# A change to a kernel

A Trainium2 kernel in raw Bass. Each change is traced through the code before it is run; then its result is given, and at the end why.

## The inputs

From the reference program:

~~~python
kernel_name = 'mk_adaln_ffn_d2_seqx_r4_dd6d52'
~~~

The reference program's inputs, by name, type and shape:

~~~text
x: float32 [128, 64, 1024]
cond_128: float32 [128, 128]
fside_S_0: float32 [64]
L0_cond_W0: float32 [128, 128]
L0_cond_b0: float32 [128]
L0_cond_W1: float32 [128, 128]
L0_cond_b1: float32 [128]
L0_cond_W2: float32 [128, 8]
L0_cond_b2: float32 [8]
L0_cond_weight: float32 [8, 64, 64, 1]
L0_cond_bias_k: float32 [8, 64]
L0_ffn_A: float32 [1024, 128]
L0_ffn_B: float32 [1024, 128]
L0_ffn_bias: float32 [1024]
L1_cond_weight: float32 [64, 16, 9]
L1_cond_c_weight: float32 [64, 128]
L1_ffn_W_up: float32 [1024, 1024]
L1_ffn_gate_w: float32 [4, 1024]
L1_ffn_expert_bias: float32 [4]
L1_ffn_lora_A: float32 [4, 8, 1024]
L1_ffn_lora_B: float32 [4, 1024, 8]
~~~

## The kernel

This version passes the check below. Lines that stand in the diff are not repeated here, as marked.

~~~python
import concourse.bass as bass
from concourse import mybir
from contextlib import ExitStack
NB = 128
C = 64
L = 1024
RK = 128
E = 4
R = 8
NG = 4
NS = 32
WC = 36 + L
CH = [(0, 380), (380, 344), (724, 336)]
OFF = [36, 0, 0]
NA = [43, 43, 42]
A0 = [0, 43, 86]
XR = 5
YR = 3
def adaln_ffn(nc, x, cond, fside, W0, b0, W1, b1, W2, b2, wk, bias_k, A, B, fbias,
              cw, ccw, Wup, gate, ebias, loA, loB, out):
    fp32 = mybir.dt.float32
    f32r = mybir.dt.float32r
    ALU = mybir.AluOpType
# ... lines 24 to 29 stand in the diff
    tapD = nc.dram_tensor("tap_scratch", (C, 16, 24), fp32, kind="Internal").ap()
    ctx = ExitStack()
    with ctx:
        place = {"": (nc.sbuf_base + 31) // 32 * 32}
        def sb(name, shape, dt=fp32):
            size = 4
            for n in shape[1:]:
                size *= n
            place[name] = place[""]
            place[""] += (size + 31) // 32 * 32
            assert place[""] <= nc.sbuf_usable_end
            return nc.alloc_sbuf_tensor_at(name, shape, dt, offset=place[name])
        def over(name, base, shape, start=0):
            return nc.alloc_sbuf_tensor_at(name, shape, fp32, offset=place[base] + 4 * start)
        Wh = sb("Wh", [128, 8, WC], f32r)
        Wl = sb("Wl", [128, 8, WC], f32r)
        Ah = sb("Ah", [128, 8, 128], f32r)
        Al = sb("Al", [128, 8, 128], f32r)
        Bh = sb("Bh", [128, 8, RK], f32r)
        Bl = sb("Bl", [128, 8, RK], f32r)
        Th = sb("Th", [128, NG, 2, 8, 16], f32r)
        Tl = sb("Tl", [128, NG, 2, 8, 16], f32r)
        Ls = sb("Ls", [96, L], f32r)
        biasb = sb("biasb", [128, L])
        ident = sb("ident", [128, 128])
        cb = sb("cb", [128, NB, NG])
        csB = sb("csB", [128, 1])
        ebb = sb("ebb", [128, E])
        wts = sb("wts", [128, E])
# ... lines 59 to 77 stand in the diff
        sc = sb("sc", [128, E])
        m2 = sb("m2", [128, 1])
        zm = sb("zm", [128, E * R])
        zs = sb("zs", [128, 96])
        zst = sb("zst", [96, 128], f32r)
        O = [ctx.enter_context(nc.psum_tensor(f"O{i}", [128, 512], fp32)) for i in range(3)]
        F = [ctx.enter_context(nc.psum_tensor(f"F{i}", [128, 512], fp32)) for i in range(5)]
        P = O + F
        queues = {e: [] for e in ("pe", "act", "dve", "pool", "sp")}
        sems, counts = {}, {}
        def do(engine, emit, after=(), sem=None, by=1):
            queues[engine].append((emit, [a for a in after if a], sem, by))
            if sem is None:
                return None
            if sem not in sems:
                sems[sem] = ctx.enter_context(nc.semaphore(sem))
                counts[sem] = 0
            counts[sem] += by
            return sem, counts[sem]
        def play(engine, eng):
            known = {}
            for emit, after, sem, by in queues[engine]:
                for name, value in after:
                    if known.get(name, 0) < value:
                        eng.wait_ge(sems[name], value)
                        known[name] = value
                ins = emit(eng)
                if sem is not None:
                    ins.then_inc(sems[sem], by)
        def load(dst, src, after=(), sem="d_set"):
            return do("sp", lambda e: e.dma_start(dst, src), after, sem, 16)
        def seq(*emits):
            def go(e):
                for f in emits:
                    last = f(e)
                return last
            return go
        def flat(t, n):
            return t[:, :, :].bitcast(fp32).rearrange("p a b -> p (a b)")[:, 0:n]
        xflat = xin[:, :, :].rearrange("p a b -> p (a b)")
        cnd = xflat[:, 0:128]
        W0s = xflat[:, 128:256]
        W1s = xflat[:, 256:384]
        W2s = xflat[:, 384:392]
        b2s = xflat[:, 392:400]
        b0s = xflat[:, 400:401]
        b1s = xflat[:, 401:402]
        fsc = xflat[:, 404:408]
        cwn = xflat[0:64, 512:640]
        bks = xflat[0:8, 640:704]
        condT = xflat[:, 768:896]
        h1 = xflat[:, 896:1024]
        h2 = xflat[:, 1024:1152]
        att = xflat[:, 1152:1160]
        atn = xflat[:, 1160:1168]
        nmx = xflat[:, 1168:1169]
        ssum = xflat[:, 1169:1170]
        rs = xflat[:, 1170:1171]
        ones = xflat[:, 1171:1172]
        attT = xflat[0:8, 1184:1312]
        ccT = xflat[:, 1312:1376]
        agbs = xflat[:, 1408:1472]
        wks = x1[:, :, :, :].rearrange("p a b c -> p (a b c)")[0:8, 0:4096]
        aggS = over("aggS", "yh", [128, C, 32])
        aggS2 = over("aggS2", "yl", [128, C, 32])
        taps = over("taps", "xTl", [64, 16, 24])
        tapn = over("tapn", "xTl", [64, 16, 9], 384)
        cwX = over("cwX", "xTl", [128, NG, 8, 16], 1024)
        Uw = over("Uw", "xTh", [128, C, 16])
        Braw = over("Braw", "Xlo", [128, 8, RK])
        Araw = over("Araw", "Xlo", [128, 8, RK], 1024)
        LBr = over("LBr", "Xhi", [128, 8, E, R])
        LB3 = over("LB3", "Xhi", [128, 8, 3, E * R], 256)
        Graw = over("Graw", "Xhi", [36, L], 1024)
        do("pool", lambda e: e.memset(ident[:, :], 0.0), sem="g_id")
        d_id = do("pool", lambda e: e.affine_select(out=ident[:, :], in_=ident[:, :], compare_op=ALU.not_equal,
                                                    fill=1.0, base=0, pattern=[[-1, 128]], channel_multiplier=1),
                  [("g_id", 1)], "g_id")
        for i in range(E):
            do("pool", lambda e, i=i: e.memset(wts[:, i:i + 1], float(E - i)))
        do("pool", lambda e: e.memset(agg[:, :, :], 0.0), sem="g_agg0")
        d_on = do("pool", lambda e: e.memset(ones, 1.0), sem="g_id")
        d_tap0 = do("pool", lambda e: e.memset(taps[:, :, :], 0.0), sem="g_id")
        lc = load(cnd, cond, sem="d_cnd")
        load(W0s, W0, sem="d_mlp")
        load(b0s, b0.rearrange("(p a) -> p a", a=1), sem="d_mlp")
        load(W1s, W1, sem="d_mlp")
        load(b1s, b1.rearrange("(p a) -> p a", a=1), sem="d_mlp")
# ... lines 166 to 172 stand in the diff
        load(cwn, ccw, sem="d_cc")
        for r in range(8):
            lcc = do("sp", lambda e, r=r: e.dma_start(fsc[16 * r:16 * r + 16, :], fside.rearrange("(g o) -> o g", o=16), allow_slow_non_contiguous=True), (), "d_cc", 16)
        load(biasb[:, :], fbias.rearrange("(a n) -> a n", a=1).broadcast_to([128, L]), sem="d_lo")
        load(ebb[:, :], ebias.rearrange("(a n) -> a n", a=1).broadcast_to([128, E]), sem="d_lo")
        load(Graw[0:4, :], gate, sem="d_lo")
        load(Graw[4:36, :], loA.rearrange("e r h -> (e r) h"), sem="d_lo")
        for e_ in range(E):
            llo = load(LBr[:, :, e_, :], loB[e_].rearrange("(m p) r -> p m r", p=128), sem="d_lo")
        for k in range(9):
            vt = do("dve", lambda e, k=k: e.tensor_copy(taps[:, :, 15 - k:16 - k], tapn[:, :, k:k + 1]),
                    [lt, d_tap0], "v_tap")
        st = do("sp", lambda e: e.dma_start(tapD, taps[:, :, :]), [vt], "d_tapw", 16)
        for r in range(8):
            lu = load(Uw[r::8, :, :], tapD[:, :, 7 - r:23 - r].rearrange("o i m -> i o m"), [st], "d_tapr")
        for blk in range(2):
            src = Uw[:, :, 8 - 8 * blk:16 - 8 * blk].rearrange("p (g o) r -> p g r o", g=NG)
            t_h = [do("dve", lambda e, g=g, blk=blk, src=src: e.tensor_copy(Th[:, g, blk], src[:, g]), [lu], "v_set")
                   for g in range(NG)]
            for g in range(NG):
                t_set = do("dve", lambda e, g=g, blk=blk, src=src: e.tensor_tensor(
                    Tl[:, g, blk], src[:, g], Th[:, g, blk].bitcast(fp32), ALU.subtract), [t_h[g]], "v_set")
        pc = do("pe", lambda e: e.transpose(F[4][:, 0:128], cnd, ident[:, :]), [lc, d_id], "p_set")
        ac = do("act", lambda e: e.activation(condT, F[4][:, 0:128], ACT.Copy), [pc], "a_set")
        p1 = do("pe", lambda e: e.matmul(F[4][:, 128:256], W0s, condT, start=True, stop=True), [ac, lm], "p_set")
        a1 = do("act", lambda e: e.activation(h1, F[4][:, 128:256], ACT.Gelu, bias=b0s), [p1], "a_set")
        p2 = do("pe", lambda e: e.matmul(F[4][:, 256:384], W1s, h1, start=True, stop=True), [a1], "p_set")
        a2 = do("act", lambda e: e.activation(h2, F[4][:, 256:384], ACT.Gelu, bias=b1s), [p2], "a_set")
        p3 = do("pe", lambda e: e.matmul(F[4][:, 384:392], h2, W2s, start=True, stop=True), [a2], "p_set")
        w1 = do("dve", lambda e: e.tensor_tensor(att, F[4][:, 384:392], b2s, ALU.add), [p3, lm], "v_set")
        w2 = do("dve", lambda e: e.tensor_reduce(nmx, att, AX.X, ALU.max, negate=True), [w1], "v_set")
        a3 = do("act", lambda e: e.activation(atn, att, ACT.Exp, bias=nmx, accum_out=ssum), [w2], "a_set")
        w3 = do("dve", lambda e: e.reciprocal(rs, ssum), [a3], "v_set")
        w4 = do("dve", lambda e: e.tensor_scalar(att, atn, rs, None, ALU.mult), [w3, a3], "v_set")
        p4 = do("pe", lambda e: e.transpose(F[3][0:8, 0:128], att, ident[:, :]), [w4], "p_set")
        w5 = do("dve", lambda e: e.tensor_copy(attT, F[3][0:8, 0:128]), [p4], "v_set")
        last = [None] * 8
        for c in range(8):
            pg = do("pe", lambda e, c=c: e.matmul(P[c % 4][:, :], attT, wks[:, 512 * c:512 * c + 512],
                                                  start=True, stop=True), [w5, lk, last[c - 4] if c >= 4 else None], "p_set")
            dst = (aggS, aggS2)[c // 4][:, :, 8 * (c % 4):8 * (c % 4) + 8]
            last[c] = do("dve", lambda e, c=c, dst=dst: e.tensor_copy(
                dst.rearrange("p i o -> p o i"), P[c % 4][:, :].rearrange("p (o i) -> p o i", o=8)), [pg], "v_set")
        pb = do("pe", lambda e: e.matmul(F[4][:, 0:64], attT, bks, start=True, stop=True), [w5, lk], "p_set")
        vb = do("dve", lambda e: e.tensor_copy(agbs, F[4][:, 0:64]), [pb], "v_set")
        for h in range(2):
            do("sp", lambda e, h=h: e.dma_start(aggD[:, :, 32 * h:32 * h + 32],
                                                (aggS, aggS2)[h][:, :, :]), [last[4 * h + 3]], "d_agw", 16)
        d_agw = do("sp", lambda e: e.dma_start(agbD, agbs), [vb], "d_agw", 16)
        b_h = do("act", lambda e: e.activation(Bh[:, :, :], Braw[:, :, :], ACT.Copy), [lab], "a_set")
        b_l = do("dve", lambda e: e.tensor_tensor(Bl[:, :, :], Braw[:, :, :], Bh[:, :, :].bitcast(fp32), ALU.subtract), [b_h], "v_set")
        pcs = do("pe", seq(*[lambda e, c=c: e.matmul(F[3][:, 0:1], Braw[:, c, :], ones, start=c == 0, stop=c == 7)
                             for c in range(8)]), [lab, d_on, w5], "p_set")
        csb = do("dve", lambda e: e.tensor_copy(csB[:, :], F[3][:, 0:1]), [pcs], "v_set")
        for h in range(2):
            pa = do("pe", seq(*[lambda e, h=h, c=c: e.transpose(F[h][:, 128 * c:128 * c + 128], Araw[:, 4 * h + c, :], ident[:, :])
                                for c in range(4)]), [lab, last[7], d_id], "p_set")
            ah = do("act", lambda e, h=h: e.activation(Ah[:, 4 * h:4 * h + 4, :].rearrange("p a b -> p (a b)"), F[h][:, :], ACT.Copy),
                    [pa], "a_set")
            al = do("dve", lambda e, h=h: e.tensor_tensor(Al[:, 4 * h:4 * h + 4, :].rearrange("p a b -> p (a b)"), F[h][:, :],
                                                          Ah[:, 4 * h:4 * h + 4, :].rearrange("p a b -> p (a b)").bitcast(fp32),
                                                          ALU.subtract), [ah], "v_set")
        pcc = do("pe", lambda e: e.transpose(F[4][:, 64:128], cwn, ident[0:64, 0:64]), [lcc, vb], "p_set")
        acc = do("dve", lambda e: e.tensor_copy(ccT, F[4][:, 64:128]), [pcc], "v_set")
        for g in range(NG):
            vx = do("dve", lambda e, g=g: e.tensor_copy(cwX[:, g], ccT[:, 16 * g:16 * g + 16].unsqueeze(1).broadcast_to([128, 8, 16])),
                    [acc], "v_set")
        for g in range(NG):
            pcb = do("pe", lambda e, g=g: e.matmul(F[2][:, 128 * g:128 * g + 128], cwX[:, g].rearrange("p r o -> p (r o)"), condT,
                                                   start=True, stop=True), [vx, ac], "p_set")
        for g in range(NG):
            vcb = do("dve", lambda e, g=g: e.tensor_scalar(cb[:, :, g], F[2][:, 128 * g:128 * g + 128], fsc[:, g:g + 1], None, ALU.add),
                     [pcb, lcc], "v_set")
        LB2 = LBr[:, :, :, :].rearrange("p m e r -> p m (e r)")
        for t in range(2):
            l_h = do("dve", lambda e, t=t: e.tensor_copy(LB3[:, :, t, :].bitcast(f32r), LB2), [llo], "v_set")
        l_l = do("dve", lambda e: e.tensor_tensor(LB3[:, :, 2, :].bitcast(f32r), LB2, LB3[:, :, 0, :], ALU.subtract), [l_h], "v_set")
        for h in range(2):
            pl = do("pe", seq(*[lambda e, h=h, m=m: e.transpose(F[h][0:96, 128 * m:128 * m + 128],
# ... lines 252 to 293 stand in the diff
                src = aggD[4 * s + b:4 * s + b + 3:2].rearrange("q c o -> c q o")
# ... lines 295 to 331 stand in the diff
        def slot(s, q):
            return (2 * s + q) % XR
        def unit_xb(s, q):
            t = 2 * s + q
            xs = xin[:, q, :].rearrange("p (a c) -> p c a", c=8)
            bs = biasb[:, :].rearrange("p (a c) -> p c a", c=8)
            o = x1[:, slot(s, q)]
            for h in range(2):
                dst = o[:, 4:8, 0:128] if h == 0 else o[:, 0:4, 1:129]
                T["xb", s, q] = do("pool", lambda e, h=h, dst=dst: e.tensor_tensor(dst, xs[:, 4 * h:4 * h + 4, :], bs[:, 4 * h:4 * h + 4, :], ALU.add),
                                   [T["x", s], g_(("f", t - XR, 2)), g_(("rx", (t - XR) // 2, (t - XR) % 2)), zp1, zp2, llo], "g_xb")
        def unit_o(s, i):
            q, h = i // 2, i % 2
            ms = []
            for n_, (w, m) in enumerate(((vh, Ah), (vh, Al), (vl, Ah))):
# ... lines 347 to 364 stand in the diff
            T["xs", s] = do("dve", lambda e: e.tensor_tensor(Xlo[:, :, :, :], Xlo[:, :, :, :].bitcast(fp32),
                                                            Xhi[:, :, :, :].bitcast(fp32), ALU.subtract), [T["xs1", s]], "v_xs")
        def unit_c(s, g):
            ms = []
            for blk in range(2):
                for n_, (w, m) in enumerate(((Th, Xhi), (Tl, Xhi), (Th, Xlo))):
# ... lines 371 to 394 stand in the diff
            ms = []
# ... lines 396 to 402 stand in the diff
            a = do("dve", lambda e: e.tensor_tensor(lg[:, :], O[0][:, 0:4], ebb[:, :], ALU.add), [T["cc", t, 0]], "v_z")
            a = do("dve", lambda e: e.reduce_max(mx[:, :], lg[:, :], AX.X), [a], "v_z")
            a = do("dve", lambda e: e.scalar_tensor_tensor(out=sc[:, :], in0=lg[:, :], scalar=mx[:, 0:1], in1=wts[:, :],
                                                           op0=ALU.is_equal, op1=ALU.mult), [a, d_on], "v_z")
            a = do("dve", lambda e: e.reduce_max(m2[:, :], sc[:, :], AX.X), [a], "v_z")
            a = do("dve", lambda e: e.scalar_tensor_tensor(
                out=zm[:, :].rearrange("p (e r) -> p e r", e=E), in0=sc[:, :].unsqueeze(2).broadcast_to([128, E, R]),
                scalar=m2[:, 0:1], in1=z, op0=ALU.is_equal, op1=ALU.mult), [a], "v_z")
            zz = zs[:, :].rearrange("p (t n) -> p t n", t=3)
            a = do("dve", lambda e: e.tensor_copy(zz[:, 0::2, :].bitcast(f32r), zm[:, :].unsqueeze(1).broadcast_to([128, 2, 32])),
                   [a, g_(("zt", t - 1))], "v_z")
            T["zc", t] = do("dve", lambda e: e.tensor_tensor(zz[:, 1, :].bitcast(f32r), zm[:, :], zz[:, 0, :], ALU.subtract), [a], "v_z")
        def unit_zt(t):
            T["zt", t] = do("pe", lambda e: e.transpose(O[2][0:96, 0:128], zs[:, :], ident[:, :]), [T["zc", t], g_(("f", t - 1, 2))], "p_zt")
            T["zst", t] = do("act", lambda e: e.activation(zst[:, :], O[2][0:96, 0:128], ACT.Copy), [T["zt", t], g_(("dl", t - 1, 2))], "a_zt")
        def unit_dl(t, c):
            n0, w_ = 8 * A0[c], 8 * NA[c]
            T["dl", t, c] = do("pe", lambda e: e.matmul(O[c][:, OFF[c]:OFF[c] + w_], zst[:, :], Ls[:, n0:n0 + w_], start=False, stop=True,
                                                        skip_group_check=True), [T["zst", t], l_s], "p_dl")
        def unit_f(t, c):
            n0, na = 8 * A0[c], NA[c]
            src = O[c][:, OFF[c]:OFF[c] + 8 * na].rearrange("p (a c) -> p a c", c=8)
            dst = osb[:, n0:n0 + 8 * na].rearrange("p (a c) -> p a c", c=8)
            xs = x1[:, t % XR].rearrange("p r j -> p j r")
            do("dve", lambda e: e.tensor_tensor(dst[:, :, 0:4], src[:, :, 0:4], xs[:, A0[c]:A0[c] + na, 4:8], ALU.add),
               [T["dl", t, c], g_(("st", t - 1)), T["x1", t // 2, 2 * (t % 2) + 1]])
            T["f", t, c] = do("dve", lambda e: e.tensor_tensor(dst[:, :, 4:8], src[:, :, 4:8], xs[:, A0[c] + 1:A0[c] + 1 + na, 0:4], ALU.add),
                              (), "v_f")
            if c == 2:
                T["st", t] = do("sp", lambda e: e.dma_start(out_v[t], osb[:, :]), [T["f", t, 2]], "d_st", 16)
        hooks = {}
        def hook(n_, fn, *a):
            hooks.setdefault(n_, []).append((fn, a))
        for q in range(2):
            hook(24 * q + 7, "zc", q)
            hook(24 * q + 14, "zt", q)
# ... lines 439 to 448 stand in the diff
            sa, sb_ = it + 2, it + 1
            for n_ in range(48):
                if it >= 0:
                    step_c(2 * it + n_ // 24, n_ % 24 // 8, n_ % 8)
                for name, a in hooks.get(n_, ()):
# ... lines 454 to 460 stand in the diff
                                load_x(sa + 1)
# ... lines 462 to 468 stand in the diff
                            unit_zc(t)
                        elif name == "zt":
                            unit_zt(t)
                        else:
                            unit_dl(t, a[1])
                            unit_f(t, a[1])
        do("sp", lambda e: e.nop(), [("d_st", 16 * 2 * NS), ("d_agw", 48), ("d_tapw", 16)])
        block = ctx.enter_context(nc.Block())
        @block.sync
        def _(eng):
            play("sp", eng)
        @block.gpsimd
        def _(eng):
            play("pool", eng)
        @block.scalar
        def _(eng):
            play("act", eng)
        @block.vector
        def _(eng):
            play("dve", eng)
        @block.tensor
# ... lines 490 to 500 stand in the diff
        'L1_ffn_W_up', 'L1_ffn_gate_w', 'L1_ffn_expert_bias', 'L1_ffn_lora_A', 'L1_ffn_lora_B']
def kernel(**inputs):
    import numpy as _np
    import concourse.bacc as _bacc
    from concourse import mybir as _mybir
    from concourse.bass_utils import run_bass_kernel_spmd as _run
    nc = _bacc.Bacc("TRN2", target_bir_lowering=False, num_devices=1)
    arrays, args = {}, []
    for name in _INS:
        a = _np.ascontiguousarray(inputs[name])
        arrays[f"in_{name}_dram"] = a
        args.append(nc.dram_tensor(f"in_{name}_dram", a.shape, _mybir.dt.from_np(a.dtype), kind="ExternalInput").ap())
    o = nc.dram_tensor("out_0_dram", (NB, C, L), _mybir.dt.float32, kind="ExternalOutput").ap()
    adaln_ffn(nc, *args, o)
    r = _run(nc, [arrays], core_ids=[0])
    return r.results[0]["out_0_dram"]
~~~

## The check

Each version is built for the chip and then run in the instruction-level simulator with its race detector on. The run must end, and the outputs must be finite and agree with the reference within bounds. A version can fail by a data race, a semaphore race, a deadlock, NaN or inf, wrong values, a read of memory that it has not written, or a refusal by the build. The simulator fills memory that was never written with NaN and refuses most reads of bytes that still belong to an earlier tile.

## Change 1, to the kernel above

~~~diff
--- before.py
+++ after.py
@@ -24,6 +24,7 @@
     ACT = mybir.ActivationFunctionType
     AX = mybir.AxisListType
     x_v = x.rearrange("b c l -> (b c) l").rearrange("(s q p) l -> s p q l", q=2, p=128)
+    z_v = x.rearrange("b c l -> (b c) l").rearrange("(s t i) l -> s i t l", t=8, i=32)
     out_v = out.rearrange("b c l -> (b c) l").rearrange("(t p) l -> t p l", p=128)
     aggD = nc.dram_tensor("agg_scratch", (NB, C, C), fp32, kind="Internal").ap()
     agbD = nc.dram_tensor("agb_scratch", (NB, C), fp32, kind="Internal").ap()
@@ -59,19 +60,21 @@
         xin = sb("xin", [128, 2, L])
         xTh = sb("xTh", [128, 8, 256], f32r)
         xTl = sb("xTl", [128, 8, 256], f32r)
-        D = over("D", "xTh", [128, NG, 512])
-        uT = sb("uT", [128, 256])
+        xTr = over("xTr", "xTl", [128, 8, 256])
+        zin = sb("zin", [128, 8, 256])
+        D = sb("D", [128, 2, 512])
         u = sb("u", [128, 256])
         agg = sb("agg", [128, 2, 128])
         agb = sb("agb", [128, 256])
-        v = sb("v", [128, 256])
         vh = sb("vh", [128, 256], f32r)
         vl = sb("vl", [128, 256], f32r)
+        v = over("v", "vl", [128, 256])
         x1 = sb("x1", [128, XR, 8, 129])
         Xlo = sb("Xlo", [128, 4, NG, 129], f32r)
         Xhi = sb("Xhi", [128, 4, NG, 129], f32r)
         yh = sb("yh", [128, YR, 8, 128], f32r)
         yl = sb("yl", [128, YR, 8, 128], f32r)
+        yr = over("yr", "yl", [128, YR, 8, 128])
         osb = sb("osb", [128, L])
         lg = sb("lg", [128, E])
         mx = sb("mx", [128, 1])
@@ -166,7 +169,8 @@
         load(W2s, W2, sem="d_mlp")
         lm = load(b2s, b2.rearrange("(a k) -> a k", a=1).broadcast_to([128, 8]), sem="d_mlp")
         lt = load(tapn[:, :, :], cw, sem="d_tap")
-        load(Braw[:, :, :], B.rearrange("(j c) k -> j c k", c=8), sem="d_ab")
+        for a in range(4):
+            load(Braw[32 * a:32 * a + 32, :, :], B[256 * a:256 * a + 256, :].rearrange("(c i) k -> i c k", i=32), sem="d_ab")
         lab = load(Araw[:, :, :], A.rearrange("(j c) k -> j c k", c=8), sem="d_ab")
         load(wks, wk.rearrange("k o i a -> k (o i a)"), sem="d_wk")
         lk = load(bks, bias_k, sem="d_wk")
@@ -252,42 +256,58 @@
                                                                LB3[:, 4 * h + m].rearrange("p t n -> p (t n)"), ident[:, :])
                                 for m in range(4)]), [l_l, al], "p_set")
             l_s = do("act", lambda e, h=h: e.activation(Ls[:, 512 * h:512 * h + 512], F[h][0:96, :], ACT.Copy), [pl], "a_set")
-        pg = do("pe", seq(*[lambda e, c=c: e.transpose(F[3][:, 36 * c:36 * c + 36], Graw[:, c::8], ident[0:36, 0:36])
-                            for c in range(8)]), [llo, csb], "p_set")
+        def sorted_copy(engine, dst, src, after, sem):
+            for r in range(2):
+                d_ = dst.rearrange("p (b r q i) -> p b r q i", b=4, r=2, q=4)[:, :, r]
+                s_ = src.rearrange("p (b i q r) -> p b r q i", b=4, i=32, q=4)[:, :, r]
+                if engine == "act":
+                    t_ = do("act", lambda e, d_=d_, s_=s_: e.activation(d_, s_, ACT.Copy), after, sem)
+                else:
+                    t_ = do(engine, lambda e, d_=d_, s_=s_: e.tensor_copy(d_, s_), after, sem)
+            return t_
+        gs = sorted_copy("act", osb[0:36, :], Graw[:, :], [llo], "a_set")
+        pg = do("pe", seq(*[lambda e, c=c: e.transpose(F[3][:, 36 * c:36 * c + 36], osb[0:36, 128 * c:128 * c + 128], ident[0:36, 0:36])
+                            for c in range(8)]), [gs, csb], "p_set")
         gh = do("act", lambda e: e.activation(Wh[:, :, 0:36], F[3][:, 0:288].rearrange("p (c n) -> p c n", c=8), ACT.Copy), [pg], "a_set")
         gl = do("dve", lambda e: e.tensor_tensor(Wl[:, :, 0:36], F[3][:, 0:288].rearrange("p (c n) -> p c n", c=8),
                                                  Wh[:, :, 0:36].bitcast(fp32), ALU.subtract), [gh], "v_set")
         x1f = x1[:, :, :, :].rearrange("p a b c -> p (a b c)")
         yhf = over("yhf", "yh", [128, YR * L])
         ylf = over("ylf", "yl", [128, YR * L])
-        stage = [x1f[:, 0:1024], x1f[:, 1024:2048], x1f[:, 2048:3072], x1f[:, 3072:4096],
-                 yhf[:, 2048:3072], ylf[:, 2048:3072], yhf[:, 0:1024], ylf[:, 0:1024]]
-        after = [[last[7], pg]] * 4 + [[], []] + [[("d_agw", 48)]] * 2
-        rel = {}
-        wl = [None, None]
+        raw = [x1f[:, 1024 * i:1024 * i + 1024] for i in range(4)]
+        srt = [yhf[:, 2048:3072], ylf[:, 2048:3072], yhf[:, 0:1024], ylf[:, 0:1024]]
+        wl, ws, pws, rel = {}, {}, {}, {}
+        n = 0
         for m in range(8):
-            wl[m // 4] = load(stage[m], Wup[128 * m:128 * m + 128, :], after[m], f"d_wup{m // 4}")
-        n = 0
-        w_done = None
-        for half in range(2):
-            for c in range(8):
+            wl[m] = load(raw[m % 4], Wup[128 * m:128 * m + 128, :], [last[7], ws.get(m - 4)], f"d_wup{m % 4}")
+            ws[m] = sorted_copy("act" if m % 2 else "pool", srt[m % 4], raw[m % 4],
+                                [wl[m], pws.get(m - 4)] + ([("d_agw", 48)] if m % 4 > 1 else []), "a_ws" if m % 2 else "g_ws")
+            for h in range(2):
                 bank = P[n % 8]
-                pre = [wl[half], d_id, rel.get(n - 8)] + ([l_s, vcb, gl, csb, vb, l_l, al] if n == 0 else [])
-                pw = do("pe", seq(*[lambda e, m=m, c=c, bank=bank, half=half: e.transpose(
-                    bank[:, 128 * m:128 * m + 128], stage[4 * half + m][:, c::8], ident[:, :]) for m in range(4)]), pre, "p_w")
-                lo, hi = 36 + 512 * half, 36 + 512 * half + 512
-                aw = do("act", lambda e, bank=bank, c=c, lo=lo, hi=hi: e.activation(Wh[:, c, lo:hi], bank[:, :], ACT.Copy), [pw], "a_w")
-                rel[n] = w_done = do("dve", lambda e, bank=bank, c=c, lo=lo, hi=hi: e.tensor_tensor(
-                    Wl[:, c, lo:hi], bank[:, :], Wh[:, c, lo:hi].bitcast(fp32), ALU.subtract), [aw], "v_w")
+                pws[m] = pw = do("pe", seq(*[lambda e, m=m, h=h, c=c, bank=bank: e.transpose(
+                    bank[:, 128 * c:128 * c + 128], srt[m % 4][:, 512 * h + 128 * c:512 * h + 128 * c + 128], ident[:, :])
+                    for c in range(4)]), [ws[m], d_id, rel.get(n - 8)] + ([l_s, vcb, gl, csb, vb, l_l, al] if n == 0 else []), "p_w")
+                lo, hi = 36 + 128 * m, 36 + 128 * m + 128
+                src = bank[:, :].rearrange("p (c n) -> p c n", c=4)
+                aw = do("act", lambda e, src=src, h=h, lo=lo, hi=hi: e.activation(Wh[:, 4 * h:4 * h + 4, lo:hi], src, ACT.Copy), [pw], "a_w")
+                rel[n] = w_done = do("dve", lambda e, src=src, h=h, lo=lo, hi=hi: e.tensor_tensor(
+                    Wl[:, 4 * h:4 * h + 4, lo:hi], src, Wh[:, 4 * h:4 * h + 4, lo:hi].bitcast(fp32), ALU.subtract), [aw], "v_w")
                 n += 1
         zp1 = do("pool", lambda e: e.memset(x1[:, :, 0:4, 0:1], 0.0), [pw], "g_set")
         zp2 = do("pool", lambda e: e.memset(x1[:, :, 4:8, 128:129], 0.0), [pw], "g_set")
         T = {}
+        evac = {}
         def g_(key):
-            return T.get(key)
+            if key[1] < 0 or (key[0] == "u" and key[1] >= NS):
+                return None
+            return T[key]
         def load_x(s):
             T["x", s] = do("sp", lambda e: e.dma_start(xin[:, :, :], x_v[s]),
-                           [g_(("xb", s - 1, 1)), g_(("tx", s - 1, 3))] + ([pg, vcb, pcb, w_done, ("d_agw", 48)] if s == 0 else []), "d_x", 16)
+                           [g_(("xb", s - 1, 1))] + ([pg, vcb, pcb, w_done, ("d_agw", 48)] if s == 0 else []), "d_x", 16)
+        def load_z(s):
+            for a in range(4):
+                T["z", s] = do("sp", lambda e, a=a: e.dma_start(zin[32 * a:32 * a + 32, :, :], z_v[s, :, :, 256 * a:256 * a + 256]),
+                               [g_(("tz", s - 1, 1))], "d_z", 16)
         def load_ag(s):
             prev = [g_(("v", s - 1)), g_(("vv", s - 1))] + ([("d_agw", 48), ("g_agg0", 1)] if s == 0 else [])
             for b in range(2):
@@ -295,37 +315,33 @@
                 do("sp", lambda e, b=b, src=src: e.dma_start(agg[64 * b:64 * b + 64, :, 64 * b:64 * b + 64], src), prev, "d_ag", 16)
             src = agbD[4 * s:4 * s + 4, :].rearrange("(a b) o -> a (b o)", a=1).broadcast_to([128, 256])
             T["ag", s] = do("sp", lambda e: e.dma_start(agb[:, :], src), prev, "d_ag", 16)
-        def unit_tx(s, i):
-            q, h = i // 2, i % 2
-            T["tx", s, i] = do("pe", seq(*[lambda e, c=c: e.transpose(F[i][:, 128 * c:128 * c + 128], xin[:, q, 4 * h + c::8], ident[:, :])
-                                           for c in range(4)]), [T["x", s], g_(("yl", s - 2, i)), g_(("x1", s - 1, i)), w_done], "p_tx")
-            dh = xTh[:, 4 * h:4 * h + 4, 128 * q:128 * q + 128]
-            dl = xTl[:, 4 * h:4 * h + 4, 128 * q:128 * q + 128]
-            src = F[i][:, :].rearrange("p (c t) -> p c t", c=4)
-            T["txh", s, i] = do("act", lambda e: e.activation(dh, src, ACT.Copy),
-                                [T["tx", s, i], g_(("td", s - 2, 3)), g_(("u", s - 1)), t_set], "a_txh")
-            T["txl", s, i] = do("dve", lambda e: e.tensor_tensor(dl, src, dh.bitcast(fp32), ALU.subtract),
-                                [T["txh", s, i], g_(("u", s - 1))], "v_txl")
+        def unit_tz(s, q):
+            src = zin[:, 4 * q:4 * q + 4, :].rearrange("p t (k i) -> p t k i", i=32)
+            dst = xTr[:, :, 128 * q:128 * q + 128].rearrange("p k (t i) -> p t k i", i=32)
+            T["tz", s, q] = do("dve", lambda e: e.transpose(dst, src), [T["z", s], g_(("u", s - 1)), t_set, g_(("txl", s - 1, q)), vx], "v_tz")
+            dh, dl, dr = (t_[:, :, 128 * q:128 * q + 128] for t_ in (xTh, xTl, xTr))
+            T["txh", s, q] = do("act", lambda e: e.activation(dh, dr, ACT.Copy), [T["tz", s, q], g_(("u", s - 1)), t_set], "a_txh")
+            T["txl", s, q] = do("pool", lambda e: e.tensor_tensor(dl, dr, dh.bitcast(fp32), ALU.subtract), [T["txh", s, q]], "g_txl")
         def unit_u(s, half):
             ms = []
             for c in range(4 * half, 4 * half + 4):
                 for n_, (w, m) in enumerate(((Bh, xTh), (Bh, xTl), (Bl, xTh))):
                     ms.append(lambda e, c=c, w=w, m=m, n_=n_: e.matmul(F[4][:, 0:256], w[:, c, :], m[:, c, :],
                                                                       start=c == 0 and n_ == 0, stop=c == 7 and n_ == 2))
-            T["u", s] = do("pe", seq(*ms), [T["txl", s, 3], g_(("vv", s - 1)), b_h, b_l], "p_u")
+            T["u", s] = do("pe", seq(*ms), [T["txl", s, 0], T["txl", s, 1], g_(("vv", s - 1)), b_h, b_l], "p_u")
             if half:
-                T["ut", s] = do("act", lambda e: e.activation(uT[:, :], F[4][:, 0:256], ACT.Copy), [T["u", s], g_(("tu", s - 1))], "a_u")
+                T["ut", s] = do("act", lambda e: e.activation(u[:, :], F[4][:, 0:256], ACT.Copy), [T["u", s], g_(("v", s - 1))], "a_u")
         def unit_tu(s):
-            T["tu", s] = do("pe", seq(*[lambda e, q=q: e.transpose(F[4][:, 128 * q:128 * q + 128], uT[:, 128 * q:128 * q + 128], ident[:, :])
+            T["tu", s] = do("pe", seq(*[lambda e, q=q: e.transpose(F[4][:, 128 * q:128 * q + 128], u[:, 128 * q:128 * q + 128], ident[:, :])
                                         for q in range(2)]), [T["ut", s]], "p_tu")
-            T["tuu", s] = do("act", lambda e: e.activation(u[:, :], F[4][:, 0:256], ACT.Copy), [T["tu", s], g_(("v", s - 1))], "a_tu")
+            T["tuu", s] = do("act", lambda e: e.activation(u[:, :], F[4][:, 0:256], ACT.Copy), [T["tu", s]], "a_tu")
         def unit_v(s):
             T["v", s] = do("pe", seq(*[lambda e, q=q: e.matmul(F[4][:, 128 * q:128 * q + 128], u[:, 128 * q:128 * q + 128], agg[:, q, :],
                                                                start=True, stop=True) for q in range(2)]),
                            [T["tuu", s], T["ag", s]], "p_v")
             T["vv", s] = do("dve", lambda e: e.scalar_tensor_tensor(out=v[:, :], in0=agb[:, :], scalar=csB[:, 0:1], in1=F[4][:, 0:256],
                                                                     op0=ALU.mult, op1=ALU.add),
-                            [T["v", s], T["ag", s], g_(("vh", s - 1)), csb, g_(("vl", s - 1))], "v_v")
+                            [T["v", s], T["ag", s], g_(("vh", s - 1)), csb, g_(("vl", s - 1)), g_(("o", s - 1, 3))], "v_v")
             T["vh", s] = do("act", lambda e: e.activation(vh[:, :], v[:, :], ACT.Copy), [T["vv", s], g_(("o", s - 1, 3))], "a_vh")
             T["vl", s] = do("dve", lambda e: e.tensor_tensor(vl[:, :], v[:, :], vh[:, :].bitcast(fp32), ALU.subtract),
                             [T["vh", s], g_(("o", s - 1, 3))], "v_vl")
@@ -347,18 +363,18 @@
                 ms.append(lambda e, w=w, m=m, n_=n_: e.matmul(F[i][:, :], w[:, 128 * q:128 * q + 128],
                                                              m[:, 4 * h:4 * h + 4, :].rearrange("p c a -> p (c a)"),
                                                              start=n_ == 0, stop=n_ == 2))
-            T["o", s, i] = do("pe", seq(*ms), [T["vl", s], g_(("txl", s, i)), g_(("dd", s - 1, i)), ah, al], "p_o")
+            T["o", s, i] = do("pe", seq(*ms), [T["vl", s], evac.get(i), w_done, ah, al], "p_o")
             o = x1[:, slot(s, q)]
             dst = o[:, 4:8, 0:128] if h == 0 else o[:, 0:4, 1:129]
-            T["x1", s, i] = do("dve", lambda e: e.tensor_tensor(dst, F[i][:, :].rearrange("p (c a) -> p c a", c=4), dst, ALU.add),
+            evac[i] = T["x1", s, i] = do("dve", lambda e: e.tensor_tensor(dst, F[i][:, :].rearrange("p (c a) -> p c a", c=4), dst, ALU.add),
                                [T["o", s, i], T["xb", s, q]], "v_x1")
-            if h:
-                for b in range(2):
-                    for g in range(NG):
-                        p0 = 64 * b + 16 * g
-                        T["rx", s, q] = do("sp", lambda e, b=b, g=g, p0=p0: e.dma_start(
-                            Xlo[:, 2 * q + b, g, :].bitcast(fp32), x1[p0:p0 + 16, slot(s, q), :, :]),
-                            [T["x1", s, i], g_(("c", s - 1, 3)), b_l, pa], "d_rx", 16)
+        def unit_rx(s, q):
+            for b in range(2):
+                for g in range(NG):
+                    p0 = 64 * b + 16 * g
+                    T["rx", s, q] = do("sp", lambda e, b=b, g=g, p0=p0: e.dma_start(
+                        Xlo[:, 2 * q + b, g, :].bitcast(fp32), x1[p0:p0 + 16, slot(s, q), :, :]),
+                        [T["x1", s, 2 * q], T["x1", s, 2 * q + 1], g_(("c", s - 1, 3)), b_l, pa], "d_rx", 16)
         def unit_xs(s):
             T["xs1", s] = do("act", lambda e: e.activation(Xhi[:, :, :, :], Xlo[:, :, :, :].bitcast(fp32), ACT.Copy),
                              [T["rx", s, 1], g_(("c", s - 1, 3)), pl, pg], "a_xs")
@@ -371,24 +387,24 @@
                     ms.append(lambda e, w=w, m=m, blk=blk, n_=n_: e.matmul(
                         F[g][:, :], w[:, g, blk].rearrange("p r o -> p (r o)"), m[:, :, g, blk:blk + 128],
                         start=blk == 0 and n_ == 0, stop=blk == 1 and n_ == 2))
-            T["c", s, g] = do("pe", seq(*ms), [T["xs", s], g_(("txl", s + 1, g)), g_(("x1", s, g)), t_set], "p_c")
-            T["dd", s, g] = do("dve", lambda e: e.tensor_tensor(
-                D[:, g, :].rearrange("p (b j) -> p b j", b=4), F[g][:, :].rearrange("p (b j) -> p b j", b=4),
+            T["c", s, g] = do("pe", seq(*ms), [T["xs", s], evac.get(g), t_set], "p_c")
+            evac[g] = T["dd", s, g] = do("dve", lambda e: e.tensor_tensor(
+                D[:, g % 2, :].rearrange("p (b j) -> p b j", b=4), F[g][:, :].rearrange("p (b j) -> p b j", b=4),
                 cb[:, 4 * s:4 * s + 4, g].unsqueeze(2).broadcast_to([128, 4, 128]), ALU.add),
-                [T["c", s, g], g_(("u", s + 1)), g_(("td", s - 1, 3)), vcb], "v_d")
-        def unit_td(s, b):
-            q, bb = b // 2, b % 2
+                [T["c", s, g], T["ty", s, g - 2, 1] if g > 1 else g_(("ty", s - 1, g + 2, 1)), vcb], "v_d")
+        def unit_ty(s, g):
+            for q in range(2):
+                src = D[:, g % 2, 256 * q:256 * q + 256].rearrange("p (b i) -> p b i", i=32)
+                dst = yr[:, (2 * s + q) % YR].rearrange("p (k r) (b n) -> p b k r n", r=2, b=2)[:, :, :, :, 16 * g:16 * g + 16]
+                pt = 2 * s + q - YR
+                T["ty", s, g, q] = do("dve", lambda e, dst=dst, src=src: e.transpose(dst, src),
+                                      [T["dd", s, g], g_(("cc", pt, 2)), pw, ("d_agw", 48)], "v_ty")
+        def unit_ys(s, q):
             ys = (2 * s + q) % YR
-            T["td", s, b] = do("pe", seq(*[lambda e, g=g: e.transpose(F[b][:, 128 * g:128 * g + 128], D[:, g, 128 * b:128 * b + 128], ident[:, :])
-                                           for g in range(NG)]), [T["dd", s, 3], g_(("x1", s + 1, b))], "p_td")
-            src = F[b][:, :].rearrange("p (g r o) -> p r g o", g=NG, r=8)
-            dh = yh[:, ys, :, 64 * bb:64 * bb + 64].rearrange("p r (g o) -> p r g o", g=NG)
-            dl = yl[:, ys, :, 64 * bb:64 * bb + 64].rearrange("p r (g o) -> p r g o", g=NG)
-            pt = 2 * s + q - YR
-            wait = [T["td", s, b], g_(("cc", pt, 2)), pw, ("d_agw", 48)]
-            T["yh", s, b] = do("act", lambda e: e.activation(dh, src, ACT.Copy), wait, "a_yh")
-            T["yl", s, b] = do("dve", lambda e: e.tensor_tensor(dl, src, dh.bitcast(fp32), ALU.subtract),
-                               [T["yh", s, b], g_(("cc", pt, 2))], "v_yl")
+            T["yh", s, q] = do("act", lambda e: e.activation(yh[:, ys], yr[:, ys], ACT.Copy),
+                               [T["ty", s, 3, q], g_(("cc", 2 * s + q - YR, 2)), pw, ("d_agw", 48)], "a_yh")
+            T["yl", s, q] = do("dve", lambda e: e.tensor_tensor(yl[:, ys], yr[:, ys], yh[:, ys].bitcast(fp32), ALU.subtract),
+                               [T["yh", s, q]], "v_yl")
         def step_c(t, c, k):
             ys = t % YR
             c0, w_ = CH[c]
@@ -396,7 +412,7 @@
             for n_, (w, m) in enumerate(((yh, Wh), (yh, Wl), (yl, Wh))):
                 ms.append(lambda e, w=w, m=m, n_=n_: e.matmul(O[c][:, 0:w_], w[:, ys, k, :], m[:, k, c0:c0 + w_],
                                                              start=k == 0 and n_ == 0, stop=k == 7 and n_ == 2))
-            T["cc", t, c] = do("pe", seq(*ms), [g_(("yl", t // 2, 2 * (t % 2) + 1)), g_(("f", t - 1, c)), w_done,
+            T["cc", t, c] = do("pe", seq(*ms), [T["yl", t // 2, t % 2], g_(("f", t - 1, c)), w_done,
                                                 g_(("zst", t)) if c == 2 else None], "p_cc")
         def unit_zc(t):
             z = O[0][:, 4:36].rearrange("p (e r) -> p e r", e=E)
@@ -439,10 +455,10 @@
             hook(24 * q + 17, "dl", q, 0)
             hook(24 * q + 23, "dl", q, 1)
             hook(24 * q + 23, "dl", q, 2)
-        A_AT = PLAN["A"]
         for name, at in PLAN.items():
             for n_, a in at:
                 hook(n_, name, *a)
+        load_z(0)
         load_x(0)
         load_ag(0)
         for it in range(-2, NS):
@@ -454,7 +470,9 @@
                     if name == "A":
                         if sa < NS:
                             kind, *arg = a
-                            dict(tx=unit_tx, u=unit_u, tu=unit_tu, v=unit_v, xb=unit_xb, o=unit_o)[kind](sa, *arg)
+                            dict(tz=unit_tz, u=unit_u, tu=unit_tu, v=unit_v, xb=unit_xb, o=unit_o, rx=unit_rx)[kind](sa, *arg)
+                            if kind == "tz" and arg[0] == 1 and sa + 1 < NS:
+                                load_z(sa + 1)
                             if kind == "v" and sa + 1 < NS:
                                 load_ag(sa + 1)
                             if kind == "xb" and arg[0] == 1 and sa + 1 < NS:
@@ -462,7 +480,7 @@
                     elif name == "B":
                         if 0 <= sb_ < NS:
                             kind, *arg = a
-                            dict(xs=unit_xs, c=unit_c, td=unit_td)[kind](sb_, *arg)
+                            dict(xs=unit_xs, c=unit_c, ty=unit_ty, ys=unit_ys)[kind](sb_, *arg)
                     elif it >= 0:
                         t = 2 * it + a[0]
                         if name == "zc":
@@ -490,11 +508,11 @@
         def _(eng):
             play("pe", eng)
 PLAN = {
-    "A": [(0, ("xb", 0)), (0, ("tx", 0)), (2, ("tx", 1)), (4, ("tx", 2)), (6, ("tx", 3)),
-          (10, ("u", 0)), (12, ("u", 1)), (14, ("tu",)), (18, ("v",)),
-          (28, ("xb", 1)), (29, ("o", 0)), (31, ("o", 1)), (37, ("o", 2)), (39, ("o", 3))],
-    "B": [(9, ("xs",)), (20, ("c", 0)), (22, ("c", 1)), (24, ("c", 2)), (26, ("c", 3)),
-          (33, ("td", 0)), (35, ("td", 1)), (41, ("td", 2)), (43, ("td", 3))],
+    "A": [(0, ("tz", 0)), (1, ("tz", 1)), (2, ("xb", 0)),
+          (12, ("u", 0)), (14, ("u", 1)), (16, ("tu",)), (18, ("v",)),
+          (21, ("o", 0)), (22, ("o", 1)), (27, ("xb", 1)), (30, ("rx", 0)), (35, ("o", 2)), (37, ("o", 3)), (37, ("rx", 1))],
+    "B": [(8, ("xs",)), (24, ("c", 0)), (25, ("c", 1)), (25, ("ty", 0)), (27, ("c", 2)), (27, ("ty", 1)), (29, ("c", 3)), (29, ("ty", 2)),
+          (30, ("ty", 3)), (31, ("ys", 0)), (31, ("ys", 1))],
 }
 _INS = ['x', 'cond_128', 'fside_S_0', 'L0_cond_W0', 'L0_cond_b0', 'L0_cond_W1', 'L0_cond_b1', 'L0_cond_W2', 'L0_cond_b2',
         'L0_cond_weight', 'L0_cond_bias_k', 'L0_ffn_A', 'L0_ffn_B', 'L0_ffn_bias', 'L1_cond_weight', 'L1_cond_c_weight',
~~~

### Trace

1. Hunks in diff order.
- `z_v`: a second view of x, `[s, i, t, l]`.
- Allocation: `zin` is new (8192 B) and `D` gets its own 4096 B. `uT` goes, and `v` moves over `vl`. `xTr` lies over `xTl`, `yr` over `yl`.
- `Braw` is loaded by four DMAs on `d_ab`, with a new row order.
- `sorted_copy`: `Graw` goes through `osb`, and Wup through `raw` (x1) into `srt` (yh/yl), with semaphores `a_ws`, `g_ws` and `d_wup0..3`.
- `g_` now indexes `T[key]`. `load_z` is added on `d_z`.
- `unit_tx` becomes `unit_tz` (DVE transpose, ACT, Pool). `u` replaces `uT`.
- `evac` guards F[0..3]. `unit_rx` is split off.
- `unit_td` becomes `unit_ty` and `unit_ys`. `PLAN` is re-timed.

2. Space, per partition. Wh and Wl take 2*33920 = 67840. Ah, Al, Bh, Bl, Th and Tl take 24576, giving 92416. Ls and biasb give 100608, ident 101120, cb 103168, three small ones 103264. xin, xTh, xTl and zin (32768) give 136032. D gives 140128. u, agg, agb, vh and vl (5120) give 145248. x1 (20640) gives 165888, Xlo and Xhi (16512) 182400, yh and yl (24576) 206976, osb 211072. The four 32-byte tiles, zm, zs and zst (1152) give 212224. The Trainium skill gives about 208 KiB usable, which is 212992. That leaves 768 B, less whatever `nc.sbuf_base` holds. It fits unless the base is large; the base is not printed.

3. Does the new x layout match B? `zin[32a+i, t, l']` holds x row 256s+32t+i, column 256a+l'. The 32x32 transpose leaves `xTr[32a+j, k, 128q+32t'+i]` = row 256s+128q+32t'+i, feature 256a+32k+j. `"(c i) k -> i c k"` with i=32 puts B row 256a+32c+i at partition 32a+i, chunk c. They agree. `csB` sums all rows, so order does not matter there. The last `d_ab` value counts all five DMAs.

4. Does y match Wup? A D partition is 16*r8+o = 32q+16r+o with r8=2q+r, and its column is 32jb+i. `unit_ty` puts this at partition 32q+i, chunk 2jb+r, column 64bb+16g+o. The feature is 8(32jb+i)+2q+r = 256jb+8i+2q+r. `sorted_copy` puts source column 256b+8i+2q+r at 256b+128r+32q+i, which is chunk 2b+r, position 32q+i. They agree, for Graw too. Wh columns 36+128m..+128 with chunks 4h..4h+3 cover all 8x1024 in 16 trips.

5. Are the transposes legal? Both are SBUF to SBUF, fp32, in multiples of 32; the skill's transpose table gives VectorE exactly 32x32 blocks in SBUF. The `ty` source is `[128,8,32]` and its destination `[128,2,4,2,16]`, 256 elements each; k and r merge (256 = 2*128). The destination has at most four free dims, within the ISA's 4-D layout. Whether the builder wants equal shapes is not shown, so a small risk stays.

6. Can `g_` raise KeyError, now that absent keys are not None? With sa=it+2 and sb_=it+1:
- `xb(s,0)` at n=2 wants f(2it-1,2), from n=47 of the previous trip. `xb(s,1)` at 27 wants f(2it,2), from n=23.
- `rx(s,0)` at 30 wants c(s-1,3), from n=29 of this trip.
- `ty` at 25 with q=1 wants cc(2it,2), complete at n=23.
- `dd(s,2)` at 27 wants ty(s,0), from 25. `dd(s,3)` at 29 wants ty(s,1), from 27.
- `vv` at 18 wants o(s-1,3), from 37.
- At it=-2 the previous-index keys are negative. At it=30 only B and the t steps run.
All keys exist. Every wait therefore names earlier-emitted work, and the literal `("d_agw", 48)` counts three emitted DMAs, so no cycle forms.

7. Wup staging. `raw` lies over `wks`; the loads wait `last[7]`, which follows the last matmul reading it. Load m=4 waits `ws[0]`, and `ws[4]` waits `pws[0]`. `srt[2]` and `srt[3]` overlie aggS and aggS2, and wait 48. `srt[0]` and `srt[1]` start at float 2048, past both. `zp1` and `zp2` wait the last `pw`, which waited `ws[7]`. `osb` is free before `unit_f`: DVE passed `gl`, which waited `gh`, which waited `pg`.

8. xTl's earlier tenants: does `tz(0)` overwrite `cwX` while PE reads it? It waits only `vx`, but DVE has already executed `vcb`'s wait on `pcb`. taps and tapn are closed by DVE's wait on `lu`, behind `st`. `txh` waits `t_set` for Uw.

9. Removing `tx` removed PE's `w_done` wait ahead of `u(0)`. F[4] is P[7], last read by trip n=15's ACT copy and `rel[15]`. `u(0)` at n=12 precedes `o(0)`, which names `w_done`. Is F[4] free? `u(0)` waits `txl`, which waits `txh` on ACT, which waits `tz` on DVE. `tz` sits behind `w_done` on DVE, `txh` behind that copy on ACT. The skill's PSUM page calls both queues strict FIFO, and `tz` also waits for a DMA. Moreover `w_done` itself waited `aw`. A stale read would need a later DVE instruction to complete before an earlier one. That closes it, though through queue order rather than a named wait.

10. In-place chains. tz(s,q) waits u(s-1) and txl(s-1,q); `txl` on Pool reads and writes the same elements after `txh`. `vv` waits vh, vl and o(s-1,3) before overwriting `v`, which is `vl`'s bytes. `u` is written by `ut` after v(s-1), read by `tu`, and rewritten by `tuu` after `tu`. `yl` waits `yh`, which waits ty(s,3,q), and that count includes all earlier `ty`. The zin reload waits tz(s,1), a count past tz(s,0).

11. PSUM F[0..3]. o0 at 21 sets evac[0]=x1(sa,0), and c0 at 24 waits it. dd then sets evac, and the next trip's o0 waits that. o2 at 35 waits dd(s,2). The first `o` also waits `w_done`. D half g%2 waits ty two groups back. `rx` waits both x1 halves and c(s-1,3); its zero pads come through `xb` after `zp1` and `zp2`.

12. Slots. At it=4, ty writes t=10 and 11 into slots 1 and 2. They wait cc(7,2) and cc(8,2), the last readers of those slots, while t=9 reads slot 0. At it=30 the same relation holds for t=62 and 63, with cc(59,2) and cc(60,2).

13. Weighing. No certain fault was found. The riskiest new access is `u(0)` writing F[4], closed by the `T["txl", s, 1]` wait, through `txh` and `tz`, behind `w_done`. Next come the 768-byte margin and the unequal shapes in `e.transpose(dst, src)`. The forecast is that the version passes.

Verdict before the run: it passes the check (chance of passing: 82 in 100).

### Result

The version passed the check.

## Why change 1 passed

A near version failed with a data race:

~~~text
RaceCondition: Single-core race (core 0)
WRITE(yr_81) without proper synchronization with prior op READ(yl_80) which is PE instruction #273, but this WRITE is only synchronized with PE instructions through #270.
Prior Instruction I-6507 :  PE Matmult out=[dt.float32@O1_set:[[512, 128], [1, 344]]] in=[dt.float32r@Wh_49_set+5680:[[8480, 128], [1, 344]], dt.float32r@yl_80_set+640:[[3072, 128], [1, 128]]] start_tensor_calc=False stop_tensor_calc=False tile_size=(128, 128) tile_position=(0, 0)  update:S[p_cc]++1
[cut]
~~~

From that version to this one (the hunks that bear on the fault; 3 others are left out):

~~~diff
--- before.py
+++ after.py
@@ -297,6 +297,9 @@
         zp2 = do("pool", lambda e: e.memset(x1[:, :, 4:8, 128:129], 0.0), [pw], "g_set")
         T = {}
+        evac = {}
         def g_(key):
-            return T.get(key)
+            if key[1] < 0 or (key[0] == "u" and key[1] >= NS):
+                return None
+            return T[key]
         def load_x(s):
             T["x", s] = do("sp", lambda e: e.dma_start(xin[:, :, :], x_v[s]),
@@ -507,8 +510,8 @@
 PLAN = {
     "A": [(0, ("tz", 0)), (1, ("tz", 1)), (2, ("xb", 0)),
-          (14, ("u", 0)), (16, ("u", 1)), (18, ("tu",)), (20, ("v",)),
-          (27, ("xb", 1)), (28, ("o", 0)), (31, ("o", 1)), (35, ("o", 2)), (37, ("o", 3))],
-    "B": [(3, ("xs",)), (10, ("c", 0)), (12, ("c", 1)), (12, ("ty", 0)), (15, ("c", 2)), (15, ("ty", 1)), (19, ("c", 3)), (19, ("ty", 2)),
-          (21, ("ty", 3)), (23, ("ys", 0)), (29, ("ys", 1))],
+          (12, ("u", 0)), (14, ("u", 1)), (16, ("tu",)), (18, ("v",)),
+          (21, ("o", 0)), (22, ("o", 1)), (27, ("xb", 1)), (30, ("rx", 0)), (35, ("o", 2)), (37, ("o", 3)), (37, ("rx", 1))],
+    "B": [(8, ("xs",)), (24, ("c", 0)), (25, ("c", 1)), (25, ("ty", 0)), (27, ("c", 2)), (27, ("ty", 1)), (29, ("c", 3)), (29, ("ty", 2)),
+          (30, ("ty", 3)), (31, ("ys", 0)), (31, ("ys", 1))],
 }
 _INS = ['x', 'cond_128', 'fside_S_0', 'L0_cond_W0', 'L0_cond_b0', 'L0_cond_W1', 'L0_cond_b1', 'L0_cond_W2', 'L0_cond_b2',
~~~

The tightest place is the reuse of a `yr`/`yl` slot. `unit_ty` for s = it+1, q = 1 writes slot (2s+1)%3, last read by t = 2it, and waits `g_(("cc", pt, 2))` with pt = 2it. That key is final only once `step_c` has emitted chunk 2, k = 7, at n = 23.

In `PLAN` the first `ty` is now at 25, so the wait carries the full `p_cc` count. The rule comes from the code: `do` takes the wait value when the instruction is emitted.

The near version had `("ty", 0)` at 12 and `("ty", 1)` at 15, before chunk 2 starts at n = 16. `T.get` returned `None`, and `do` drops such waits silently. The message names the reader left uncovered. `Wh_49_set+5680` is 5*1060+380, and `yl_80_set+640` is slot 0, k = 5, so this is chunk 1 at n = 13, one step after the n = 12 hook. The write is likely that `ty` for q = 1.

The new `g_` returns `T[key]`, so a key not yet emitted fails the build instead of vanishing. It would not catch a partial count, such as `ty` at 19 or 21 reading chunk 2's key mid-chunk; only the position in `PLAN` prevents that.

On a chip. No chip run of this version is shown, and a pass in the simulator leaves that open.

The trace in hindsight. The forecast was right. Step 6 decided it: "`ty` at 25 with q=1 wants cc(2it,2), complete at n=23"; step 12 confirmed the slots with t=10, 11 and 62, 63. The sum in step 2 recounts to 212224 bytes, and the pass settles its open doubt over `nc.sbuf_base`, as well as the one in step 5 over unequal shapes in `e.transpose(dst, src)`. Step 13 ranked `u(0)` on F[4] as the riskiest access, while the near run broke on the `ty` slot that steps 6 and 12 had already closed.

To carry over. When a hand-scheduled plan is re-timed and waits are looked up in a table at emission, check for each hook that the key already holds its final count at that position, since an absent key looked up with `T.get` removes the wait without a sign.
